# A change to a kernel

A Trainium2 kernel in Tile for eight cores. Each change is traced through the code before it is run; then its result is given, and at the end why.

## The inputs

From the reference program:

~~~python
kernel_name = 'mk_macaron_d1_jaxref_r8_f81ab6'
~~~

The reference program's inputs, by name, type and shape, before any split over the cores:

~~~text
L0_attn_x: bfloat16 [2, 1024, 128]
L0_attn_ln_g: bfloat16 [2, 128]
L0_attn_ln_b: bfloat16 [2, 128]
L0_attn_W_in: bfloat16 [2, 256, 128]
L0_attn_b_in: bfloat16 [2, 256]
L0_attn_W_h: bfloat16 [2, 128, 128]
L0_attn_b_h: bfloat16 [2, 128]
L0_attn_W_out: bfloat16 [2, 128, 128]
L0_attn_b_out: bfloat16 [2, 128]
L0_ffn_gate_w: bfloat16 [8, 128]
L0_ffn_expert_gate: bfloat16 [8, 352, 128]
L0_ffn_expert_up: bfloat16 [8, 352, 128]
L0_ffn_expert_down: bfloat16 [8, 128, 352]
L0_ffn_shared_gate: bfloat16 [352, 128]
L0_ffn_shared_up: bfloat16 [352, 128]
L0_ffn_shared_down: bfloat16 [128, 352]
~~~

## The kernel

This version passes the check below.

~~~python
from concourse import mybir, bass
AF = mybir.ActivationFunctionType
ALU = mybir.AluOpType
f32 = mybir.dt.float32
f16 = mybir.dt.float16
bf16 = mybir.dt.bfloat16
EPS = 1e-5
W = 40
N = 256 + W
K_IT = 13
E8 = 8
G = 4
BIG = 3.0e38
HC = [0, 128, 224]
TILES = [(0, 0), (1, W), (2, W + 128)]
def input_shard_spec():
    return {}
class K:
    pass
def groups():
    c = [0] + [2 * round(N * (i + 1) / G / 2) for i in range(G)]
    c[-1] = N
    return [(c[i], c[i + 1]) for i in range(G)]
def constants(k, tc):
    nc, sb = tc.nc, k.sb
    k.warm = sb.tile([128, 512], bf16, name="warm")
    nc.vector.memset(k.warm[:], 0.0)
    k.gwn = sb.tile([128, 128], bf16, name="gwn")
    nc.vector.memset(k.gwn[:], 0.0)
    k.rows = sb.tile([128, 128], bf16, name="rows")
    nc.vector.memset(k.rows[:], 0.0)
    k.xb = sb.tile([128, 3, 128], bf16, name="xb")
    nc.vector.memset(k.xb[:, 0, :], 0.0)
    k.idf = sb.tile([128, 128], f32, name="idf")
    nc.gpsimd.memset(k.idf[:], 1.0)
    nc.gpsimd.affine_select(out=k.idf[:], in_=k.idf[:], pattern=[[-1, 128]], compare_op=ALU.is_equal, fill=0.0, base=0, channel_multiplier=1)
    k.mhalf = sb.tile([128, 8], f32, name="mhalf")
    nc.gpsimd.memset(k.mhalf[:], -0.5)
    k.ones = sb.tile([128, N], f16, name="ones")
    nc.gpsimd.memset(k.ones[:], 1.0)
    masks = sb.tile([128, 8], f32, name="masks")
    nc.gpsimd.memset(masks[:], 0.5)
    nc.gpsimd.memset(masks[:, 0:1], 0.0)
    nc.gpsimd.memset(masks[:, 4:5], 0.0)
    k.masks = masks
def load(k, tc, ins):
    nc, sb = tc.nc, k.sb
    xf = ins["L0_attn_x"].rearrange("b t d -> (b t) d")
    apid = nc.scalar.partition_id()
    nc.scalar.dma_start(out=k.xb[0:W, 0, :], in_=xf[bass.ds((apid * 256 + 2048 - W) % 2048, W), :])
    nc.scalar.dma_start(out=k.xb[:, 1:3, :], in_=xf[bass.ds(apid * 256, 256), :].rearrange("(n p) d -> p n d", p=128))
    act = sb.tile([128, 1], f32, name="act")
    nc.scalar.activation(act[:], k.warm[:, 0:1], AF.Silu)
    eg = ins["L0_ffn_expert_gate"].rearrange("e h d -> (e h) d")
    eu = ins["L0_ffn_expert_up"].rearrange("e h d -> (e h) d")
    ed = ins["L0_ffn_expert_down"].rearrange("e d h -> (e d) h")
    k.egT = [sb.tile([128, 1, 1408], bf16, name="egT%d" % h) for h in range(2)]
    k.euT = [sb.tile([128, 1, 1408], bf16, name="euT%d" % h) for h in range(2)]
    k.edT = [sb.tile([128, 3, 512], bf16, name="edT%d" % h) for h in range(2)]
    k.nat = sb.tile([128, 6, 128], bf16, name="nat")
    k.sdn = sb.tile([128, 352], bf16, name="sdn")
    k.rnat = sb.tile([128, 8, 128], bf16, name="rnat")
    k.bo = sb.tile([128, 256], bf16, name="bo")
    T = nc.sync.dma_start_transpose
    for h in range(2):
        r = slice(h * 1408, (h + 1) * 1408)
        T(out=k.egT[h][:], in_=eg[r, :])
        if h == 0:
            nc.sync.dma_start(out=k.gwn[0:8, :], in_=ins["L0_ffn_gate_w"][:, :])
            for j, n in enumerate(("L0_ffn_shared_gate", "L0_ffn_shared_up")):
                nc.scalar.dma_start(out=k.nat[:, 3 * j : 3 * j + 2, :], in_=ins[n][0:256, :].rearrange("(c p) d -> p c d", p=128))
                nc.scalar.dma_start(out=k.nat[:, 3 * j + 2, :], in_=ins[n][224:352, :])
            nc.scalar.dma_start(out=k.sdn[:], in_=ins["L0_ffn_shared_down"][:, :])
        T(out=k.euT[h][:], in_=eu[r, :])
        r = slice(h * 512, (h + 1) * 512)
        T(out=k.edT[h][:, 0:2, :], in_=ed[r, 0:256])
        T(out=k.edT[h][:, 2:3, :], in_=ed[r, 224:352])
    nc.sync.dma_start(out=k.rows[0:2, :], in_=ins["L0_attn_ln_g"][:, :])
    nc.sync.dma_start(out=k.rows[2:4, :], in_=ins["L0_attn_ln_b"][:, :])
    nc.sync.dma_start(out=k.rows[4:6, :], in_=ins["L0_attn_b_h"][:, :])
    nc.sync.dma_start(out=k.rows[6:10, :], in_=ins["L0_attn_b_in"].rearrange("l (h p) -> (l h) p", p=128))
    nc.sync.dma_start(out=k.rnat[:, 0:4, :], in_=ins["L0_attn_W_in"].rearrange("l (h p) d -> p (l h) d", p=128))
    nc.sync.dma_start(out=k.rnat[:, 4:6, :], in_=ins["L0_attn_W_h"].rearrange("l p d -> p l d"))
    nc.sync.dma_start(out=k.rnat[:, 6:8, :], in_=ins["L0_attn_W_out"].rearrange("l p d -> p l d"))
    nc.sync.dma_start(out=k.bo[:], in_=ins["L0_attn_b_out"].rearrange("l d -> (l d)").unsqueeze(0).to_broadcast([128, 256]))
def prepare(k, tc):
    nc, sb, ps = tc.nc, k.sb, k.ps
    k.idb = sb.tile([128, 128], bf16, name="idb")
    nc.vector.tensor_copy(k.idb[:], k.idf[:])
    k.idh = sb.tile([128, 128], f16, name="idh")
    nc.vector.tensor_copy(k.idh[:], k.idf[:])
    k.id2 = sb.tile([128, 128], bf16, name="id2")
    nc.vector.tensor_scalar(out=k.id2[:], in0=k.idf[:], scalar1=2.0, scalar2=None, op0=ALU.mult)
    vpid = nc.vector.partition_id()
    k.mask = sb.tile([128, 1], f32, name="mask")
    nc.vector.tensor_copy(k.mask[:], k.masks[:, bass.ds(vpid, 1)])
    for _ in range(9):
        pw = ps.tile([128, 512], f32, name="pC", tag="pC")
        nc.tensor.matmul(pw[:], lhsT=k.warm[:, 0:128], rhs=k.warm[:], start=True, stop=True)
    gw = sb.tile([128, 8], f32, name="gw")
    pt = ps.tile([128, 128], bf16, name="pA", tag="pA")
    nc.tensor.transpose(pt[:], k.gwn[:], k.idb[:])
    nc.scalar.copy(gw[:], pt[:, 0:8])
    k.gw = gw[:]
def shared_weights(k, tc, part):
    nc, sb, ps = tc.nc, k.sb, k.ps
    if part == 0:
        k.sT = sb.tile([128, 6, 128], bf16, name="sT")
        for h, t in enumerate(("pA", "pB")):
            pt = ps.tile([128, 3, 128], bf16, name=t, tag=t)
            for j in range(3):
                nc.tensor.transpose(pt[:, j, :], k.nat[:, 3 * h + j, :], k.idb[:])
            nc.scalar.copy(k.sT[:, 3 * h : 3 * h + 3, :], pt[:])
        return
    pt = ps.tile([128, 3, 128], bf16, name="pC", tag="pC")
    for j in range(3):
        nc.tensor.transpose(pt[:, j, :], k.sdn[:, HC[j] : HC[j] + 128], k.idb[:])
    k.sdT = sb.tile([128, 3, 128], bf16, name="sdT")
    nc.vector.tensor_copy(k.sdT[:], pt[:])
    nc.vector.memset(k.sdT[0:32, 2, :], 0.0)
def rnn_weights(k, tc, part):
    nc, sb, ps = tc.nc, k.sb, k.ps
    if part == 0:
        k.cols = sb.tile([128, 10], f32, name="cols")
        k.lnb = sb.tile([128, 2], bf16, name="lnb")
        pt = ps.tile([128, 128], bf16, name="m", tag="m")
        nc.tensor.transpose(pt[:], k.rows[:], k.idb[:])
        nc.scalar.copy(k.cols[:], pt[:, 0:10])
        nc.scalar.copy(k.lnb[:], pt[:, 2:4])
        pt = ps.tile([128, 8, 128], bf16, name="m", tag="m")
        for j in range(8):
            nc.tensor.transpose(pt[:, j, :], k.rnat[:, j, :], k.idb[:])
        k.wT = sb.tile([128, 8, 128], bf16, name="wT")
        nc.scalar.copy(k.wT[:], pt[:])
        k.whT = k.wT[:, 4:8, :]
        k.bz = sb.tile([128, 4, 128], f16, name="bz")
        nc.gpsimd.memset(k.bz[:], 0.0)
    elif part == 1:
        pb = ps.tile([128, 4], f32, name="m", tag="m")
        for j in range(4):
            nc.tensor.matmul(pb[:, j : j + 1], lhsT=k.wT[:, j, :], rhs=k.lnb[:, j // 2 : j // 2 + 1], start=True, stop=True)
        k.win = sb.tile([128, 4, 128], f16, name="win")
        for l in range(2):
            nc.gpsimd.tensor_scalar(out=k.win[:, 2 * l : 2 * l + 2, :], in0=k.wT[:, 2 * l : 2 * l + 2, :], scalar1=k.cols[:, l : l + 1], scalar2=None, op0=ALU.mult)
        bias = sb.tile([128, 4], f32, name="bias")
        nc.scalar.copy(bias[:], pb[:])
        nc.gpsimd.tensor_tensor(out=bias[:], in0=bias[:], in1=k.cols[:, 6:10], op=ALU.add)
        for l in range(2):
            nc.gpsimd.tensor_tensor(out=bias[:, 2 * l + 1 : 2 * l + 2], in0=bias[:, 2 * l + 1 : 2 * l + 2], in1=k.cols[:, 4 + l : 5 + l], op=ALU.add)
        b3 = bias[:].unsqueeze(2)
        nc.gpsimd.tensor_copy(k.bz[:, :, 0:1], b3)
        nc.gpsimd.tensor_tensor(out=k.bz[:, :, 1:2], in0=b3, in1=k.bz[:, :, 0:1], op=ALU.subtract)
    else:
        k.bT = sb.tile([128, 4, 128], f16, name="bT")
        p = ps.tile([128, 4, 128], f16, name="m", tag="m")
        for j in range(4):
            nc.tensor.transpose(p[:, j, :], k.bz[:, j, :], k.idh[:])
        nc.scalar.copy(k.bT[:], p[:])
def norm_stats(k, tc, ap, s, o, name):
    nc = tc.nc
    st = k.wk.tile([128, 6], f32, name="bst", tag="bst")
    nc.vector.bn_stats(out=st[:], in_=ap)
    mv = k.sb.tile([128, 2], f32, name="mv_" + name)
    nc.vector.bn_aggr(out=mv[:], in_=st[:])
    return mv[:, 0:1], rsqrt(k, tc, mv[:, 1:2], s, o, name), mv[:, 1:2]
def rsqrt(k, tc, v, s, o, name, eng=None):
    nc = tc.nc
    vv = k.sb.tile([128, 1], f32, name="vv_" + name)
    r = k.sb.tile([128, 1], f32, name="rs_" + name)
    (eng or nc.vector).tensor_scalar(out=vv[:], in0=v, scalar1=s, scalar2=o, op0=ALU.mult, op1=ALU.add)
    k.last_pow = nc.gpsimd.tensor_tensor(out=r[:], in0=vv[:], in1=k.mhalf[:, 0:1], op=ALU.pow)
    return r[:]
def ffn(k, tc, aps, cols, Nc, ns, name, hook=None, res=None):
    nc = tc.nc
    sb, wk, ps = k.sb, k.wk, k.ps
    nt = len(aps)
    xT = sb.tile([128, Nc], f16, name="xT_" + name)
    xT32 = sb.tile([128, nt, 128], f32, name="xT32_" + name)
    lg = ps.tile([128, nt, 8], f32, name="acc", tag="acc")
    width = [(cols[i + 1] - cols[i]) if i + 1 < nt else 128 for i in range(nt)]
    xns = []
    for i, ap in enumerate(aps):
        xn = wk.tile([128, 128], f32, name="xn", tag="xn")
        nc.vector.tensor_scalar(out=xn[:], in0=ap, scalar1=ns[i][0], scalar2=ns[i][1], op0=ALU.subtract, op1=ALU.mult)
        xns.append(xn)
    for i in range(nt):
        t = "m" if i < 2 else "pC"
        pt = ps.tile([128, 128], f32, name=t, tag=t)
        nc.tensor.transpose(pt[:], xns[i][:], k.idf[:])
        nc.vector.tensor_copy(xT32[:, i, :], pt[:])
        nc.scalar.copy(xT[:, cols[i] : cols[i] + width[i]], pt[:, 0 : width[i]])
    for i in range(nt):
        nc.tensor.matmul(lg[:, i, :], lhsT=xT32[:, i, :], rhs=k.gw, start=True, stop=True)
    if hook:
        hook()
    lgs = wk.tile([128, nt, 8], f32, name="lgs_" + name, tag="lgs_" + name)
    nc.vector.tensor_copy(lgs[:], lg[:])
    mx = wk.tile([128, nt, 8], f32, name="mx_" + name, tag="mx_" + name)
    for i in range(nt):
        nc.vector.max(mx[:, i, :], lgs[:, i, :])
    sm = wk.tile([128, nt, 1], f32, name="sm_" + name, tag="sm_" + name)
    nc.vector.tensor_tensor(out=sm[:], in0=mx[:, :, 0:1], in1=mx[:, :, 1:2], op=ALU.add)
    z = wk.tile([128, nt, 8], f32, name="z_" + name, tag="z_" + name)
    nc.vector.scalar_tensor_tensor(out=z[:], in0=lgs[:], scalar=2.0, in1=sm[:].to_broadcast([128, nt, 8]), op0=ALU.mult, op1=ALU.subtract)
    th = wk.tile([128, nt, 8], f32, name="th_" + name, tag="th_" + name)
    nc.scalar.activation(th[:], z[:], AF.Tanh, scale=0.5)
    nc.vector.memset(mx[:, :, 2:8], BIG)
    rep = wk.tile([128, nt, 8], f32, name="rep_" + name, tag="rep_" + name)
    for i in range(nt):
        nc.vector.match_replace(rep[:, i, :], mx[:, i, :], lgs[:, i, :], -BIG)
    msk = wk.tile([128, nt, 8], f32, name="msk_" + name, tag="msk_" + name)
    nc.vector.tensor_tensor(out=msk[:], in0=rep[:], in1=lgs[:], op=ALU.not_equal)
    nc.vector.tensor_scalar(out=th[:], in0=th[:], scalar1=1.0, scalar2=0.5 / (1.0 + 1e-20), op0=ALU.add, op1=ALU.mult)
    comb = sb.tile([128, nt, 8], f16, name="comb_" + name)
    last = nc.vector.tensor_tensor(out=comb[:], in0=th[:], in1=msk[:], op=ALU.mult)
    if name == "f1":
        with tc.issue_after(last.ins):
            for h in range(2):
                nc.vector.memset(k.edT[h][0:32, 2, :], 0.0)
    xw = []
    for e in range(E8):
        pb = ps.tile([128, Nc], f32, name="m", tag="m")
        for i in range(nt):
            nc.tensor.matmul(pb[:, cols[i] : cols[i] + width[i]], lhsT=comb[:, i, e : e + 1].to_broadcast([128, 128]), rhs=k.idh[:, 0 : width[i]], start=True, stop=True)
        cb = wk.tile([128, Nc], f16, name="cb_" + name, tag="cb_" + name)
        nc.scalar.copy(cb[:], pb[:])
        t = sb.tile([128, Nc], f16, name="xw_%s%d" % (name, e))
        k.last_pool = (nc.vector if e == 0 else nc.gpsimd).tensor_tensor(out=t[:], in0=cb[:], in1=xT[:], op=ALU.mult)
        xw.append(t)
    acc = ps.tile([128, nt, 128], f32, name="acc", tag="acc")
    first = True
    if res is not None:
        for i in range(nt):
            nc.tensor.matmul(acc[:, i, :], lhsT=k.id2[:], rhs=res[i], start=(i == 0), stop=False, skip_group_check=True)
        first = False
    for e in [-1] + list(range(E8)):
        for j, h0 in enumerate(HC):
            if e < 0:
                gT, uT, dT, xu = k.sT[:, j, :], k.sT[:, 3 + j, :], k.sdT[:, j, :], xT
            else:
                o = (e % 4) * 352 + h0
                gT, uT, dT, xu = k.egT[e // 4][:, 0, o : o + 128], k.euT[e // 4][:, 0, o : o + 128], k.edT[e // 4][:, j, (e % 4) * 128 : (e % 4 + 1) * 128], xw[e]
            pg = ps.tile([128, Nc], f32, name="pA", tag="pA")
            pu = ps.tile([128, Nc], f32, name="pB", tag="pB")
            nc.tensor.matmul(pg[:], lhsT=gT, rhs=xT[:], start=True, stop=True)
            nc.tensor.matmul(pu[:], lhsT=uT, rhs=xu[:], start=True, stop=True)
            sg = k.wk8.tile([128, Nc], f16, name="sg_" + name, tag="sg_" + name)
            nc.scalar.activation(sg[:], pg[:], AF.Silu)
            hh = wk.tile([128, Nc], f16, name="hh_" + name, tag="hh_" + name)
            nc.vector.tensor_tensor(out=hh[:], in0=sg[:], in1=pu[:], op=ALU.mult)
            last = e == E8 - 1 and j == 2
            for i in range(nt):
                nc.tensor.matmul(acc[:, i, :], lhsT=hh[:, cols[i] : cols[i] + 128], rhs=dT, start=(first and i == 0), stop=last, skip_group_check=True)
            first = False
        if name == "f1" and e in (3, 4, 6):
            rnn_weights(k, tc, (3, 4, 6).index(e))
    return acc
def rnn(k, tc, l, xnT, hook):
    nc = tc.nc
    sb, wk, ps = k.sb, k.wk, k.ps
    wu, wv, wh, bu, bT = k.win[:, 2 * l, :], k.win[:, 2 * l + 1, :], k.whT[:, l, :], k.bT[:, 2 * l, :], k.bT[:, 2 * l + 1, :]
    gr = groups()
    H = [sb.tile([128, N + 2], f16, name="H%d_%d" % (l, i)) for i in range(2)]
    for i in range(2):
        nc.gpsimd.memset(H[i][:, 0:2], 0.0)
    g = [sb.tile([128, e - s], f16, name="g%d_%d" % (l, i)) for i, (s, e) in enumerate(gr)]
    a = [sb.tile([128, e - s + 2], f16, name="a%d_%d" % (l, i)) for i, (s, e) in enumerate(gr)]
    for i in range(1, G):
        nc.gpsimd.memset(a[i][:, 0:2], 0.0)
    for i, (s, e) in enumerate(gr):
        n = e - s
        pu = ps.tile([128, n], f32, name="m", tag="m")
        nc.tensor.matmul(pu[:], lhsT=bu, rhs=k.ones[:, 0:n], start=True, stop=False)
        nc.tensor.matmul(pu[:], lhsT=wu, rhs=xnT[:, s:e], start=False, stop=True)
        t = wk.tile([128, n], f16, name="tg%d" % i, tag="tg%d" % i)
        nc.scalar.activation(t[:], pu[:], AF.Tanh, scale=0.5)
        o = W if i == 0 else 0
        if o:
            nc.vector.tensor_scalar(out=g[i][:, 0:o], in0=t[:, 0:o], scalar1=1.0, scalar2=k.mask[:, 0:1], op0=ALU.add, op1=ALU.mult)
        nc.vector.tensor_scalar(out=g[i][:, o:n], in0=t[:, o:n], scalar1=0.5, scalar2=0.5, op0=ALU.mult, op1=ALU.add)
        nc.vector.tensor_scalar(out=a[i][:, 2 : 2 + n], in0=t[:], scalar1=-0.5, scalar2=0.5, op0=ALU.mult, op1=ALU.add)
    tags = ["pA", "pB", "pC", "m"]
    for it in range(K_IT):
        if it == 2:
            hook(last)
        src, dst = H[(it + 1) % 2], H[it % 2]
        for gi, (s, e) in enumerate(gr):
            n = e - s
            p = ps.tile([128, n], f32, name=tags[gi], tag=tags[gi])
            nc.tensor.matmul(p[:], lhsT=bT, rhs=k.ones[:, 0:n], start=True, stop=False)
            nc.tensor.matmul(p[:], lhsT=wv, rhs=xnT[:, s:e], start=False, stop=(it == 0))
            if it:
                nc.tensor.matmul(p[:], lhsT=wh, rhs=src[:, 1 + s : 1 + e], start=False, stop=True)
            c = wk.tile([128, n], f16, name="c%d" % gi, tag="c%d" % gi)
            last = nc.scalar.activation(c[:], p[:], AF.Tanh)
            nc.vector.tensor_tensor(out=dst[:, 2 + s : 2 + e], in0=c[:], in1=g[gi][:], op=ALU.mult)
            o = 0 if gi == 0 else 1
            v = dst[:, 2 + s - o : 2 + e]
            nc.vector.tensor_tensor_scan(out=v, data0=a[gi][:, 2 - o : 2 + n], data1=v, initial=0.0, op0=ALU.mult, op1=ALU.add)
    return H[(K_IT - 1) % 2]
def kernel(tc, ins, outs):
    nc = tc.nc
    out = outs[0]
    k = K()
    with tc.sbuf_pool(name="sb", bufs=1) as sb, tc.sbuf_pool(name="wk", bufs=3) as wk, tc.sbuf_pool(name="wk8", bufs=8) as wk8, tc.psum_pool(name="ps2", bufs=2) as ps2, tc.psum_pool(name="ps1", bufs=1) as ps1:
        k.sb, k.wk, k.wk8 = sb, wk, wk8
        class PS:
            def tile(self, shape, dt, name, tag):
                return (ps1 if tag in ("acc", "pC") else ps2).tile(shape, dt, name=name, tag=tag)
        k.ps = ps = PS()
        E = mybir.EngineType
        tl = lambda t: [t[:, i, :] for i in range(3)]
        c3 = [c for _, c in TILES]
        region = tc.manual_schedule(engines={E.PE, E.Activation, E.DVE, E.SP, E.Pool})
        region.__enter__()
        constants(k, tc)
        load(k, tc, ins)
        prepare(k, tc)
        ns = [norm_stats(k, tc, ap, 1.0, EPS, "a%d" % i) for i, ap in enumerate(tl(k.xb))]
        shared_weights(k, tc, 0)
        def hook():
            shared_weights(k, tc, 1)
            region.__exit__(None, None, None)
        acc = ffn(k, tc, tl(k.xb), c3, N, ns, "f1", hook, tl(k.xb))
        mine = sb.tile([128, 2, 128], bf16, name="mine")
        every = sb.tile([128, 8, 2, 128], bf16, name="every")
        tc.no_sync_barrier()
        with tc.collective(replica_groups=[list(range(8))], shared_outs=[every[:]], sems=1) as cc:
            (recv,) = cc.sems
            x1 = sb.tile([128, 3, 128], f32, name="x1")
            y = sb.tile([128, 3, 128], f32, name="y0")
            src = tl(acc)
            for l in range(2):
                xnT = sb.tile([128, N], f16, name="xnT%d" % l)
                ns = [norm_stats(k, tc, src[i], *((1.0 + EPS, 4.0 * EPS * EPS) if l == 0 else (1.0, EPS)), "b%d%d" % (l, i)) for i in range(3)]
                for i, c0 in TILES:
                    xn = wk.tile([128, 128], f16, name="xnh", tag="xnh")
                    nc.vector.tensor_scalar(out=xn[:], in0=src[i], scalar1=ns[i][0], scalar2=ns[i][1], op0=ALU.subtract, op1=ALU.mult)
                    pt = ps.tile([128, 128], f16, name="m", tag="m")
                    nc.tensor.transpose(pt[:], xn[:], k.idh[:])
                    w = W if i == 0 else 128
                    nc.scalar.copy(xnT[:, c0 : c0 + w], pt[:, 0:w])
                yb = sb.tile([128, 3, 128], f32, name="yb%d" % l)
                last_pow = k.last_pow.ins
                def residual(last_act):
                    with tc.issue_after(last_pow), tc.issue_after(last_act.ins):
                        residual_ops()
                def residual_ops():
                    bo = k.bo[:, l * 128 : (l + 1) * 128].unsqueeze(1).to_broadcast([128, 3, 128])
                    if l == 0:
                        for i in range(3):
                            nmu = sb.tile([128, 1], f32, name="nmu%d" % i)
                            r = rsqrt(k, tc, ns[i][2], 1.0, 4.0 * EPS, "y%d" % i, nc.gpsimd)
                            nc.gpsimd.tensor_tensor(out=nmu[:], in0=ns[i][0], in1=r, op=ALU.mult)
                            nc.gpsimd.tensor_scalar(out=nmu[:], in0=nmu[:], scalar1=-1.0, scalar2=None, op0=ALU.mult)
                            nc.scalar.activation(y[:, i, :], src[i], AF.Identity, scale=r, bias=nmu[:])
                        nc.scalar.mul(x1[:], acc[:], 0.5)
                        nc.gpsimd.tensor_tensor(out=yb[:], in0=y[:], in1=bo, op=ALU.add)
                    else:
                        nc.gpsimd.tensor_tensor(out=yb[:], in0=yn[:], in1=x1[:], op=ALU.add)
                        nc.gpsimd.tensor_tensor(out=yb[:], in0=yb[:], in1=bo, op=ALU.add)
                if l == 1:
                    yn = sb.tile([128, 3, 128], f32, name="yn")
                    for i in range(3):
                        nc.scalar.copy(yn[:, i, :], src[i])
                H = rnn(k, tc, l, xnT, residual)
                po = []
                for i, c0 in TILES:
                    if l == 1 and i == 0:
                        continue
                    p = ps.tile([128, 128], f32, name="po", tag=["pC", "pA", "pB"][i])
                    nc.tensor.matmul(p[:], lhsT=k.idf[:], rhs=yb[:, i, :], start=True, stop=False)
                    nc.tensor.matmul(p[:], lhsT=H[:, 2 + c0 : 2 + c0 + 128], rhs=k.whT[:, 2 + l, :], start=False, stop=True)
                    po.append(p[:])
                src = po
            ns = [norm_stats(k, tc, po[i], 1.0, EPS, "c%d" % i) for i in range(2)]
            acc = ffn(k, tc, po, [0, 128], 256, ns, "f2")
            x2 = sb.tile([128, 2, 128], f32, name="x2")
            for i in range(2):
                nc.scalar.copy(x2[:, i, :], po[i])
            nc.vector.scalar_tensor_tensor(out=mine[:], in0=acc[:, 0:2, :], scalar=0.5, in1=x2[:], op0=ALU.mult, op1=ALU.add)
            cc.remote_dma_broadcast_einops(every[:], mine[:], remote_sem=recv, repeat="R p t d -> S p R t d")
            cc.wait_inc(recv, 16, acquire=[every[:]])
        nc.sync.dma_start(out=out.rearrange("b t d -> (b t) d").rearrange("(r n p) d -> p r n d", n=2, p=128), in_=every[:])
~~~

## The check

Each version is built for the chip and then run in the instruction-level simulator with its race detector on. The run must end, and the outputs must be finite and agree with the reference within bounds. A version can fail by a data race, a semaphore race, a deadlock, NaN or inf, wrong values, a read of memory that it has not written, or a refusal by the build. The simulator fills memory that was never written with NaN and refuses most reads of bytes that still belong to an earlier tile. Tile gives a tile its slot at its first write; tiles of one tag take their slots in the order in which the code first writes them, while other ready work may be reordered; a deadlock over slots is found when the kernel is built.

## Change 1, to the kernel above

~~~diff
--- before.py
+++ after.py
@@ -89,13 +89,15 @@
     nc.vector.tensor_copy(k.idb[:], k.idf[:])
     k.idh = sb.tile([128, 128], f16, name="idh")
     nc.vector.tensor_copy(k.idh[:], k.idf[:])
+    k.id2h = sb.tile([128, 128], f16, name="id2h")
+    nc.vector.tensor_scalar(out=k.id2h[:], in0=k.idf[:], scalar1=2.0, scalar2=None, op0=ALU.mult)
     k.id2 = sb.tile([128, 128], bf16, name="id2")
     nc.vector.tensor_scalar(out=k.id2[:], in0=k.idf[:], scalar1=2.0, scalar2=None, op0=ALU.mult)
     vpid = nc.vector.partition_id()
     k.mask = sb.tile([128, 1], f32, name="mask")
     nc.vector.tensor_copy(k.mask[:], k.masks[:, bass.ds(vpid, 1)])
     for _ in range(9):
-        pw = ps.tile([128, 512], f32, name="pC", tag="pC")
+        pw = ps.tile([128, 512], f32, name="pB", tag="pB")
         nc.tensor.matmul(pw[:], lhsT=k.warm[:, 0:128], rhs=k.warm[:], start=True, stop=True)
     gw = sb.tile([128, 8], f32, name="gw")
     pt = ps.tile([128, 128], bf16, name="pA", tag="pA")
@@ -112,7 +114,7 @@
                 nc.tensor.transpose(pt[:, j, :], k.nat[:, 3 * h + j, :], k.idb[:])
             nc.scalar.copy(k.sT[:, 3 * h : 3 * h + 3, :], pt[:])
         return
-    pt = ps.tile([128, 3, 128], bf16, name="pC", tag="pC")
+    pt = ps.tile([128, 3, 128], bf16, name="pB", tag="pB")
     for j in range(3):
         nc.tensor.transpose(pt[:, j, :], k.sdn[:, HC[j] : HC[j] + 128], k.idb[:])
     k.sdT = sb.tile([128, 3, 128], bf16, name="sdT")
@@ -136,6 +138,8 @@
         k.bz = sb.tile([128, 4, 128], f16, name="bz")
         nc.gpsimd.memset(k.bz[:], 0.0)
     elif part == 1:
+        k.wo2 = sb.tile([128, 128], bf16, name="wo2")
+        nc.gpsimd.tensor_scalar(out=k.wo2[:], in0=k.whT[:, 3, :], scalar1=2.0, scalar2=None, op0=ALU.mult)
         pb = ps.tile([128, 4], f32, name="m", tag="m")
         for j in range(4):
             nc.tensor.matmul(pb[:, j : j + 1], lhsT=k.wT[:, j, :], rhs=k.lnb[:, j // 2 : j // 2 + 1], start=True, stop=True)
@@ -156,13 +160,43 @@
         for j in range(4):
             nc.tensor.transpose(p[:, j, :], k.bz[:, j, :], k.idh[:])
         nc.scalar.copy(k.bT[:], p[:])
-def norm_stats(k, tc, ap, s, o, name):
-    nc = tc.nc
-    st = k.wk.tile([128, 6], f32, name="bst", tag="bst")
-    nc.vector.bn_stats(out=st[:], in_=ap)
-    mv = k.sb.tile([128, 2], f32, name="mv_" + name)
-    nc.vector.bn_aggr(out=mv[:], in_=st[:])
-    return mv[:, 0:1], rsqrt(k, tc, mv[:, 1:2], s, o, name), mv[:, 1:2]
+def norm_T(k, tc, aps, s, o, dt, evac, name, tags):
+    nc, sb, wk, ps = tc.nc, k.sb, k.wk, k.ps
+    n = len(aps)
+    ident = k.idf if dt == f32 else k.idh
+    mv = sb.tile([128, n, 2], f32, name="mv_" + name)
+    st = [wk.tile([128, 6], f32, name="bst%d" % i, tag="bst%d" % i) for i in range(n)]
+    parts = [range(0, n - 1), range(n - 1, n)]
+    rs = []
+    vv = []
+    xc = [wk.tile([128, 128], dt, name="xc%d_%s" % (i, name), tag="xc%d_%s" % (i, dt)) for i in range(n)]
+    def center(i):
+        nc.vector.tensor_scalar(out=xc[i][:], in0=aps[i], scalar1=mv[:, i, 0:1], scalar2=None, op0=ALU.subtract)
+    def shift(j):
+        p = parts[j]
+        v = sb.tile([128, len(p)], f32, name="vv%d_%s" % (j, name))
+        nc.vector.tensor_scalar(out=v[:], in0=mv[:, p[0] : p[-1] + 1, 1], scalar1=s, scalar2=o, op0=ALU.mult, op1=ALU.add)
+        r = sb.tile([128, len(p)], f32, name="rs%d_%s" % (j, name))
+        k.last_pow = nc.gpsimd.tensor_tensor(out=r[:], in0=v[:], in1=k.mhalf[:, 0 : len(p)], op=ALU.pow)
+        rs.extend(r[:, q : q + 1] for q in range(len(p)))
+    for i in parts[0]:
+        nc.vector.bn_stats(out=st[i][:], in_=aps[i])
+    for i in parts[0]:
+        nc.vector.bn_aggr(out=mv[:, i, :], in_=st[i][:])
+    nc.vector.bn_stats(out=st[n - 1][:], in_=aps[n - 1])
+    shift(0)
+    nc.vector.bn_aggr(out=mv[:, n - 1, :], in_=st[n - 1][:])
+    center(0)
+    shift(1)
+    for i in range(1, n):
+        center(i)
+    for i in range(n):
+        d = wk.tile([128, 128], dt, name="dg%d_%s" % (i, name), tag="dg%d_%s" % (i, dt))
+        nc.vector.tensor_scalar(out=d[:], in0=ident[:], scalar1=rs[i], scalar2=None, op0=ALU.mult)
+        pt = ps.tile([128, 128], f32, name=tags[i], tag=tags[i])
+        nc.tensor.matmul(pt[:], lhsT=xc[i][:], rhs=d[:], start=True, stop=True)
+        evac(i, pt)
+    return mv
 def rsqrt(k, tc, v, s, o, name, eng=None):
     nc = tc.nc
     vv = k.sb.tile([128, 1], f32, name="vv_" + name)
@@ -170,29 +204,21 @@
     (eng or nc.vector).tensor_scalar(out=vv[:], in0=v, scalar1=s, scalar2=o, op0=ALU.mult, op1=ALU.add)
     k.last_pow = nc.gpsimd.tensor_tensor(out=r[:], in0=vv[:], in1=k.mhalf[:, 0:1], op=ALU.pow)
     return r[:]
-def ffn(k, tc, aps, cols, Nc, ns, name, hook=None, res=None):
+def ffn(k, tc, aps, cols, Nc, name, hook, res):
     nc = tc.nc
     sb, wk, ps = k.sb, k.wk, k.ps
     nt = len(aps)
     xT = sb.tile([128, Nc], f16, name="xT_" + name)
     xT32 = sb.tile([128, nt, 128], f32, name="xT32_" + name)
-    lg = ps.tile([128, nt, 8], f32, name="acc", tag="acc")
     width = [(cols[i + 1] - cols[i]) if i + 1 < nt else 128 for i in range(nt)]
-    xns = []
-    for i, ap in enumerate(aps):
-        xn = wk.tile([128, 128], f32, name="xn", tag="xn")
-        nc.vector.tensor_scalar(out=xn[:], in0=ap, scalar1=ns[i][0], scalar2=ns[i][1], op0=ALU.subtract, op1=ALU.mult)
-        xns.append(xn)
-    for i in range(nt):
-        t = "m" if i < 2 else "pC"
-        pt = ps.tile([128, 128], f32, name=t, tag=t)
-        nc.tensor.transpose(pt[:], xns[i][:], k.idf[:])
+    def evac(i, pt):
         nc.vector.tensor_copy(xT32[:, i, :], pt[:])
         nc.scalar.copy(xT[:, cols[i] : cols[i] + width[i]], pt[:, 0 : width[i]])
+    norm_T(k, tc, aps, 1.0, EPS, f32, evac, name, ["m", "m", "pA"])
+    lg = ps.tile([128, nt, 8], f32, name="pA", tag="pA")
     for i in range(nt):
         nc.tensor.matmul(lg[:, i, :], lhsT=xT32[:, i, :], rhs=k.gw, start=True, stop=True)
-    if hook:
-        hook()
+    hook()
     lgs = wk.tile([128, nt, 8], f32, name="lgs_" + name, tag="lgs_" + name)
     nc.vector.tensor_copy(lgs[:], lg[:])
     mx = wk.tile([128, nt, 8], f32, name="mx_" + name, tag="mx_" + name)
@@ -228,11 +254,7 @@
         k.last_pool = (nc.vector if e == 0 else nc.gpsimd).tensor_tensor(out=t[:], in0=cb[:], in1=xT[:], op=ALU.mult)
         xw.append(t)
     acc = ps.tile([128, nt, 128], f32, name="acc", tag="acc")
-    first = True
-    if res is not None:
-        for i in range(nt):
-            nc.tensor.matmul(acc[:, i, :], lhsT=k.id2[:], rhs=res[i], start=(i == 0), stop=False, skip_group_check=True)
-        first = False
+    res(acc)
     for e in [-1] + list(range(E8)):
         for j, h0 in enumerate(HC):
             if e < 0:
@@ -250,8 +272,7 @@
             nc.vector.tensor_tensor(out=hh[:], in0=sg[:], in1=pu[:], op=ALU.mult)
             last = e == E8 - 1 and j == 2
             for i in range(nt):
-                nc.tensor.matmul(acc[:, i, :], lhsT=hh[:, cols[i] : cols[i] + 128], rhs=dT, start=(first and i == 0), stop=last, skip_group_check=True)
-            first = False
+                nc.tensor.matmul(acc[:, i, :], lhsT=hh[:, cols[i] : cols[i] + 128], rhs=dT, start=False, stop=last, skip_group_check=True)
         if name == "f1" and e in (3, 4, 6):
             rnn_weights(k, tc, (3, 4, 6).index(e))
     return acc
@@ -267,9 +288,11 @@
     a = [sb.tile([128, e - s + 2], f16, name="a%d_%d" % (l, i)) for i, (s, e) in enumerate(gr)]
     for i in range(1, G):
         nc.gpsimd.memset(a[i][:, 0:2], 0.0)
-    for i, (s, e) in enumerate(gr):
+    tags = ["pA", "pA", "m", "m"]
+    def gates(i):
+        s, e = gr[i]
         n = e - s
-        pu = ps.tile([128, n], f32, name="m", tag="m")
+        pu = ps.tile([128, n], f32, name="pB", tag="pB")
         nc.tensor.matmul(pu[:], lhsT=bu, rhs=k.ones[:, 0:n], start=True, stop=False)
         nc.tensor.matmul(pu[:], lhsT=wu, rhs=xnT[:, s:e], start=False, stop=True)
         t = wk.tile([128, n], f16, name="tg%d" % i, tag="tg%d" % i)
@@ -279,13 +302,20 @@
             nc.vector.tensor_scalar(out=g[i][:, 0:o], in0=t[:, 0:o], scalar1=1.0, scalar2=k.mask[:, 0:1], op0=ALU.add, op1=ALU.mult)
         nc.vector.tensor_scalar(out=g[i][:, o:n], in0=t[:, o:n], scalar1=0.5, scalar2=0.5, op0=ALU.mult, op1=ALU.add)
         nc.vector.tensor_scalar(out=a[i][:, 2 : 2 + n], in0=t[:], scalar1=-0.5, scalar2=0.5, op0=ALU.mult, op1=ALU.add)
-    tags = ["pA", "pB", "pC", "m"]
+    def scan(it, gi):
+        (s, e), dst = gr[gi], H[it % 2]
+        o = 0 if gi == 0 else 1
+        v = dst[:, 2 + s - o : 2 + e]
+        nc.vector.tensor_tensor_scan(out=v, data0=a[gi][:, 2 - o : 2 + e - s], data1=v, initial=0.0, op0=ALU.mult, op1=ALU.add)
+    prev = None
     for it in range(K_IT):
         if it == 2:
             hook(last)
         src, dst = H[(it + 1) % 2], H[it % 2]
         for gi, (s, e) in enumerate(gr):
             n = e - s
+            if it == 0:
+                gates(gi)
             p = ps.tile([128, n], f32, name=tags[gi], tag=tags[gi])
             nc.tensor.matmul(p[:], lhsT=bT, rhs=k.ones[:, 0:n], start=True, stop=False)
             nc.tensor.matmul(p[:], lhsT=wv, rhs=xnT[:, s:e], start=False, stop=(it == 0))
@@ -294,19 +324,20 @@
             c = wk.tile([128, n], f16, name="c%d" % gi, tag="c%d" % gi)
             last = nc.scalar.activation(c[:], p[:], AF.Tanh)
             nc.vector.tensor_tensor(out=dst[:, 2 + s : 2 + e], in0=c[:], in1=g[gi][:], op=ALU.mult)
-            o = 0 if gi == 0 else 1
-            v = dst[:, 2 + s - o : 2 + e]
-            nc.vector.tensor_tensor_scan(out=v, data0=a[gi][:, 2 - o : 2 + n], data1=v, initial=0.0, op0=ALU.mult, op1=ALU.add)
+            if prev:
+                scan(*prev)
+            prev = (it, gi)
+    scan(*prev)
     return H[(K_IT - 1) % 2]
 def kernel(tc, ins, outs):
     nc = tc.nc
     out = outs[0]
     k = K()
-    with tc.sbuf_pool(name="sb", bufs=1) as sb, tc.sbuf_pool(name="wk", bufs=3) as wk, tc.sbuf_pool(name="wk8", bufs=8) as wk8, tc.psum_pool(name="ps2", bufs=2) as ps2, tc.psum_pool(name="ps1", bufs=1) as ps1:
+    with tc.sbuf_pool(name="sb", bufs=1) as sb, tc.sbuf_pool(name="wk", bufs=3) as wk, tc.sbuf_pool(name="wk8", bufs=8) as wk8, tc.psum_pool(name="ps2", bufs=2) as ps2, tc.psum_pool(name="ps1", bufs=1) as ps1, tc.psum_pool(name="ps3", bufs=3) as ps3:
         k.sb, k.wk, k.wk8 = sb, wk, wk8
         class PS:
             def tile(self, shape, dt, name, tag):
-                return (ps1 if tag in ("acc", "pC") else ps2).tile(shape, dt, name=name, tag=tag)
+                return {"acc": ps1, "pB": ps3}.get(tag, ps2).tile(shape, dt, name=name, tag=tag)
         k.ps = ps = PS()
         E = mybir.EngineType
         tl = lambda t: [t[:, i, :] for i in range(3)]
@@ -316,12 +347,14 @@
         constants(k, tc)
         load(k, tc, ins)
         prepare(k, tc)
-        ns = [norm_stats(k, tc, ap, 1.0, EPS, "a%d" % i) for i, ap in enumerate(tl(k.xb))]
         shared_weights(k, tc, 0)
         def hook():
+            region.__exit__(None, None, None)
             shared_weights(k, tc, 1)
-            region.__exit__(None, None, None)
-        acc = ffn(k, tc, tl(k.xb), c3, N, ns, "f1", hook, tl(k.xb))
+        def res(acc):
+            for i in range(3):
+                nc.tensor.matmul(acc[:, i, :], lhsT=k.id2[:], rhs=k.xb[:, i, :], start=(i == 0), stop=False, skip_group_check=True)
+        acc = ffn(k, tc, tl(k.xb), c3, N, "f1", hook, res)
         mine = sb.tile([128, 2, 128], bf16, name="mine")
         every = sb.tile([128, 8, 2, 128], bf16, name="every")
         tc.no_sync_barrier()
@@ -330,55 +363,59 @@
             x1 = sb.tile([128, 3, 128], f32, name="x1")
             y = sb.tile([128, 3, 128], f32, name="y0")
             src = tl(acc)
+            region = tc.manual_schedule(engines={E.DVE})
+            region.__enter__()
             for l in range(2):
                 xnT = sb.tile([128, N], f16, name="xnT%d" % l)
-                ns = [norm_stats(k, tc, src[i], *((1.0 + EPS, 4.0 * EPS * EPS) if l == 0 else (1.0, EPS)), "b%d%d" % (l, i)) for i in range(3)]
-                for i, c0 in TILES:
-                    xn = wk.tile([128, 128], f16, name="xnh", tag="xnh")
-                    nc.vector.tensor_scalar(out=xn[:], in0=src[i], scalar1=ns[i][0], scalar2=ns[i][1], op0=ALU.subtract, op1=ALU.mult)
-                    pt = ps.tile([128, 128], f16, name="m", tag="m")
-                    nc.tensor.transpose(pt[:], xn[:], k.idh[:])
+                def evac(i, pt):
                     w = W if i == 0 else 128
-                    nc.scalar.copy(xnT[:, c0 : c0 + w], pt[:, 0:w])
-                yb = sb.tile([128, 3, 128], f32, name="yb%d" % l)
+                    nc.scalar.copy(xnT[:, TILES[i][1] : TILES[i][1] + w], pt[:, 0:w])
+                so = (1.0 + EPS, 4.0 * EPS * EPS) if l == 0 else (1.0, EPS)
+                mv = norm_T(k, tc, src, *so, f16, evac, "l%d" % l, ["m", "m", "pA"])
                 last_pow = k.last_pow.ins
+                hl = [sb.tile([128, 3, 128], f16, name="yb%d_%d" % (l, i)) for i in range(2)]
                 def residual(last_act):
                     with tc.issue_after(last_pow), tc.issue_after(last_act.ins):
                         residual_ops()
                 def residual_ops():
                     bo = k.bo[:, l * 128 : (l + 1) * 128].unsqueeze(1).to_broadcast([128, 3, 128])
+                    yb = sb.tile([128, 3, 128], f32, name="yb%d" % l)
                     if l == 0:
                         for i in range(3):
                             nmu = sb.tile([128, 1], f32, name="nmu%d" % i)
-                            r = rsqrt(k, tc, ns[i][2], 1.0, 4.0 * EPS, "y%d" % i, nc.gpsimd)
-                            nc.gpsimd.tensor_tensor(out=nmu[:], in0=ns[i][0], in1=r, op=ALU.mult)
+                            r = rsqrt(k, tc, mv[:, i, 1:2], 1.0, 4.0 * EPS, "y%d" % i, nc.gpsimd)
+                            nc.gpsimd.tensor_tensor(out=nmu[:], in0=mv[:, i, 0:1], in1=r, op=ALU.mult)
                             nc.gpsimd.tensor_scalar(out=nmu[:], in0=nmu[:], scalar1=-1.0, scalar2=None, op0=ALU.mult)
                             nc.scalar.activation(y[:, i, :], src[i], AF.Identity, scale=r, bias=nmu[:])
                         nc.scalar.mul(x1[:], acc[:], 0.5)
                         nc.gpsimd.tensor_tensor(out=yb[:], in0=y[:], in1=bo, op=ALU.add)
                     else:
+                        yn = sb.tile([128, 3, 128], f32, name="yn")
+                        for i in range(3):
+                            nc.scalar.copy(yn[:, i, :], src[i])
                         nc.gpsimd.tensor_tensor(out=yb[:], in0=yn[:], in1=x1[:], op=ALU.add)
                         nc.gpsimd.tensor_tensor(out=yb[:], in0=yb[:], in1=bo, op=ALU.add)
-                if l == 1:
-                    yn = sb.tile([128, 3, 128], f32, name="yn")
-                    for i in range(3):
-                        nc.scalar.copy(yn[:, i, :], src[i])
+                    nc.gpsimd.tensor_copy(hl[0][:], yb[:])
+                    nc.gpsimd.tensor_tensor(out=hl[1][:], in0=yb[:], in1=hl[0][:], op=ALU.subtract)
                 H = rnn(k, tc, l, xnT, residual)
                 po = []
-                for i, c0 in TILES:
-                    if l == 1 and i == 0:
-                        continue
-                    p = ps.tile([128, 128], f32, name="po", tag=["pC", "pA", "pB"][i])
-                    nc.tensor.matmul(p[:], lhsT=k.idf[:], rhs=yb[:, i, :], start=True, stop=False)
+                for i, c0 in TILES[l:]:
+                    p = ps.tile([128, 128], f32, name="pB", tag="pB")
+                    for j in range(2):
+                        nc.tensor.matmul(p[:], lhsT=k.idh[:], rhs=hl[j][:, i, :], start=(j == 0), stop=False)
                     nc.tensor.matmul(p[:], lhsT=H[:, 2 + c0 : 2 + c0 + 128], rhs=k.whT[:, 2 + l, :], start=False, stop=True)
                     po.append(p[:])
                 src = po
-            ns = [norm_stats(k, tc, po[i], 1.0, EPS, "c%d" % i) for i in range(2)]
-            acc = ffn(k, tc, po, [0, 128], 256, ns, "f2")
-            x2 = sb.tile([128, 2, 128], f32, name="x2")
-            for i in range(2):
-                nc.scalar.copy(x2[:, i, :], po[i])
-            nc.vector.scalar_tensor_tensor(out=mine[:], in0=acc[:, 0:2, :], scalar=0.5, in1=x2[:], op0=ALU.mult, op1=ALU.add)
+            def hook():
+                region.__exit__(None, None, None)
+            def res(acc):
+                for i in range(2):
+                    c0 = TILES[i + 1][1]
+                    for j in range(2):
+                        nc.tensor.matmul(acc[:, i, :], lhsT=k.id2h[:], rhs=hl[j][:, i + 1, :], start=(i + j == 0), stop=False, skip_group_check=True)
+                    nc.tensor.matmul(acc[:, i, :], lhsT=H[:, 2 + c0 : 2 + c0 + 128], rhs=k.wo2[:], start=False, stop=False, skip_group_check=True)
+            acc = ffn(k, tc, po, [0, 128], 256, "f2", hook, res)
+            nc.vector.tensor_scalar(out=mine[:], in0=acc[:], scalar1=0.5, scalar2=None, op0=ALU.mult)
             cc.remote_dma_broadcast_einops(every[:], mine[:], remote_sem=recv, repeat="R p t d -> S p R t d")
             cc.wait_inc(recv, 16, acquire=[every[:]])
         nc.sync.dma_start(out=out.rearrange("b t d -> (b t) d").rearrange("(r n p) d -> p r n d", n=2, p=128), in_=every[:])
~~~

### Trace

**Step 1. The diff in order.**
- `prepare`: new `k.id2h` (f16, 2·identity); warm-up `pw` moves from tag `pC` to `pB`.
- `shared_weights` part 1: `pt` moves from `pC` to `pB`.
- `rnn_weights` part 1: new `k.wo2`, bf16, 2·`whT[:, 3, :]`, on gpsimd.
- `norm_stats` becomes `norm_T`: centre, then a matmul against diag(rs) in place of a transpose; tags `m`, `m`, `pA`.
- `ffn`: `lg` moves from `acc` to `pA`; `hook` and `res` are always called; `start` is False in the expert loop.
- `rnn`: gate tiles move from `m` to `pB` and into trip 0; `tags` become `pA, pA, m, m`; each scan is delayed by one group.
- Pools: `ps3` with 3 buffers for `pB`; `pC` is gone.
- `hook` exits the region before `shared_weights(1)`; `res` for f1 is a closure.
- `kernel`: a second manual region on DVE; `yb` is split into `hl[0]` and `hl[1]`; the `yn` copies move into `residual_ops`; `po` takes tag `pB`; f2 gets its own `res`; `x2` is removed.

**Step 2. Do the PSUM banks fit?** `ps2` holds `pA` and `m`, 2 each, which is 4. `ps1` holds `acc`, 1. `ps3` holds `pB`, 3. The sum is 8, and the Trainium skill's PSUM page gives 8 banks per partition. The largest tile is `pw`, 512 f32, which is 2 KiB. The space fits exactly, with no spare.

**Step 3. Is the `norm_T` matmul a scaled transpose?** `pt[m, n] = sum_k xc[k, m] * d[k, n]`, and `d` is diagonal with `rs[n]`, so the result is `xc[n, m] * rs[n]`. For n = 3, `parts` is {0, 1} and {2}; for n = 2 it is {0} and {1}. `rs` is extended by `shift(0)` and then `shift(1)`, so it follows tile order. Each `mv` slice read by `shift(j)` or `center(i)` is written by an earlier `bn_aggr`: `center(0)` and `shift(0)` follow the aggregates of part 0, and `shift(1)` follows the last one.

Can an f16 diagonal overflow? The `l == 0` offset is 4e-10, so the largest `rs` is 1/2e-5 = 50000, below the f16 maximum of 65504. It stays finite.

**Step 4. Accumulation flags.** In f1, `res` starts at `i == 0` and clears the bits of the whole bank; tiles 1 and 2 find clear bits and overwrite. In f2, `start=(i + j == 0)` holds only for (0, 0). (0, 1) adds, then `H @ wo2` adds, and (1, 0) overwrites on clear bits. After that the experts add. Half the sum is `hl0 + hl1 + H·Wout + 0.5·ffn`, which is the old `x2 + 0.5·acc`. The arithmetic agrees.

**Step 5. New names and operands.** `k.wo2` reads `k.whT`, set in part 0, which runs at e = 3, before part 1 at e = 4. Both operands are in SBUF, so gpsimd may touch them. `k.id2h` comes from `idf`, on DVE. `hl` is written in `residual_ops` at trip 2 and read after `rnn` returns. For `res` in f2, `hl` and `H` are the bindings left by `l = 1`. No name lacks a writer.

**Step 6. Slots in f1.** `pA` is written in this order: the `gw` transpose, `sT` half 0, the norm tile for i = 2, `lg`. The third needs the `gw` copy done and the fourth needs the `sT` copy done; both copies stand earlier in code order. `m` takes two norm tiles. The nine `pw` tiles on `pB` have no readers and turn over on PE writes alone. `sT` half 1 and the `sdT` tile each have a copy directly behind. Nothing here waits on a later instruction.

**Step 7. Slots in the `l = 0` recurrence.** `src` is `acc`, its own bank. `gates(0)` to `gates(3)` each take one `pB` tile whose only reader is the tanh into `t`. Four tiles over three slots turn over freely: the fourth needs only the first tanh. On exit, `TILES[0:]` gives i = 0, 1, 2, so three `po` tiles of tag `pB` are written, and all stay referenced through `src = po`. All three `pB` slots are now held.

**Step 8. When are those three released in `l = 1`?** Their readers are `bn_stats` and `center` in `norm_T`, and the moved lines in `residual_ops`:
`nc.scalar.copy(yn[:, i, :], src[i])`.
At that call `src` still names the `l = 0` tiles, because `src = po` runs only after `rnn` returns. A slot is free only after every accessor, so it waits for the `yn` copies.

When are the copies issued? `if it == 2: hook(last)` calls `residual`, with `tc.issue_after(last_act.ins)`. At that moment `last` is the tanh of trip 1, group 3. The copies are on the same engine, ACT, so each gets an edge behind that tanh and cannot be moved ahead of it.

**Step 9. What must run before that tanh?** In trip 0, group 0 of `l = 1`, `gates(0)` executes
`pu = ps.tile([128, n], f32, name="pB", tag="pB")`
and its first matmul needs a `pB` slot. All three hold `po` tiles 0, 1 and 2. Following the chain:
- the `pu` matmul waits for the release of `po[0]`;
- the release waits for the copy `yn[:, 0, :]`;
- the copy waits for the tanh of trip 1, group 3;
- that tanh reads `p`, whose third matmul reads `src[:, 1 + s : 1 + e]`, which is H from trip 0;
- that H is `c * g[gi]`, and `g[3]` comes from the tanh of `gates(3)`'s `pu`, which follows `gates(0)`'s `pu` in the `pB` order.

The chain closes on itself. Could a slot be free through some other route? `l = 0` writes three `po` tiles, `ps3` has three buffers, and no other pool serves `pB`. Could the copies be early, as in the old code? The old block `if l == 1: yn = ...` before `rnn` is the one the diff deletes. The cycle holds on every schedule.

**Step 10. The remaining places.** In trips 0 and up, `tags` puts groups 0 and 1 on `pA` and 2 and 3 on `m`, two slots each, and every `p` is read by its own tanh; this turns over. The delayed scan: at (it, 0) the scan of (it−1, 3) is emitted after the multiply into the other H buffer. The matmul for group 3 at `it` reads columns up to `e`, written by scans already emitted by then. Group 0's matmul reads columns 1 to `e0`; the scan of group 0 ran a trip earlier. Group 1's scan starts one column back, at `1 + s`, which the scan of group 0 finished beforehand. In f2 the two `l = 1` `po` tiles are read only by `norm_T`, since `x2` is gone, so they release early.

**Step 11. Weighing.** The arithmetic, the flags, the bank count and the first `rnn` all close. The one fault is in the second `rnn`: its gate tiles need `pB` slots held by tiles whose last reader is ordered behind those same gates. It is certain, not schedule-dependent, and lies in slot assignment, so it should be met while the kernel is being built. The forecast is a deadlock.

Verdict before the run: it deadlocks (chance of passing: 4 in 100).

### Result

The version deadlocked.

~~~text
concourse.bass_interp.DeadlockException: Deadlock detected!
Tile pB_1310 (needed by I-1311, InstMatmult from kernel.py::296) is waiting for a slot of tag 'pB' (without tag= or offset=, a tile's tag is its name) of pool 'ps3' (bufs=3); all of that tag's slots are held by pB_1241, pB_1245, pB_1249.
Tile pA_1407 (needed by I-1408, InstMatmult from kernel.py::320) is waiting for a slot of tag 'pA' (without tag= or offset=, a tile's tag is its name) of pool 'ps2' (bufs=2); all of that tag's slots are held by pA_1366, pA_1374.
Tile m_1423 (needed by I-1424, InstMatmult from kernel.py::320) is waiting for a slot of tag 'm' (without tag= or offset=, a tile's tag is its name) of pool 'ps2' (bufs=2); all of that tag's slots are held by m_1382, m_1390.
If the tiles on a line above must be live at the same time, raise bufs= for their tag or give some of them another tag.
Core 0, ins I-1312, InstMatmult from kernel.py::297 deadlocked waiting for instruction I-1311, InstMatmult from kernel.py::296 to start in instruction I-1312
Core 0, ins I-1314, InstActivation from kernel.py::299 deadlocked waiting for instruction I-1312, InstMatmult from kernel.py::297 to complete in instruction I-1314
Core 0, ins I-1315, InstTensorScalarPtr from kernel.py::302 deadlocked waiting for instruction I-1314, InstActivation from kernel.py::299 to complete in instruction I-1315
Core 0, ins I-1316, InstTensorScalarPtr from kernel.py::303 deadlocked waiting for instruction I-1314, InstActivation from kernel.py::299 to complete in instruction I-1316
Core 0, ins I-1316, InstTensorScalarPtr from kernel.py::303 deadlocked waiting for instruction I-1315, InstTensorScalarPtr from kernel.py::302 to start in instruction I-1316
Core 0, ins I-1317, InstTensorScalarPtr from kernel.py::304 deadlocked waiting for instruction I-1314, InstActivation from kernel.py::299 to complete in instruction I-1317
[cut]
~~~

## Trying a fix

Step 9 found this cycle. `pB_1310`, written by I-1311, is the first gate tile of the second `rnn`; `pB_1241`, `pB_1245` and `pB_1249` are the three `po` tiles. The `pA` and `m` lines likely follow from it. The `yn` copies must precede `rnn`.

~~~diff
--- before.py
+++ after.py
@@ -391,11 +391,12 @@
                         nc.gpsimd.tensor_tensor(out=yb[:], in0=y[:], in1=bo, op=ALU.add)
                     else:
-                        yn = sb.tile([128, 3, 128], f32, name="yn")
-                        for i in range(3):
-                            nc.scalar.copy(yn[:, i, :], src[i])
                         nc.gpsimd.tensor_tensor(out=yb[:], in0=yn[:], in1=x1[:], op=ALU.add)
                         nc.gpsimd.tensor_tensor(out=yb[:], in0=yb[:], in1=bo, op=ALU.add)
                     nc.gpsimd.tensor_copy(hl[0][:], yb[:])
                     nc.gpsimd.tensor_tensor(out=hl[1][:], in0=yb[:], in1=hl[0][:], op=ALU.subtract)
+                if l == 1:
+                    yn = sb.tile([128, 3, 128], f32, name="yn")
+                    for i in range(3):
+                        nc.scalar.copy(yn[:, i, :], src[i])
                 H = rnn(k, tc, l, xnT, residual)
                 po = []
~~~

Outside `residual`, the copies carry no edge behind a tanh and need the finished `po` tiles, not the gates. With `bn_stats` and `center` also done, all three `pB` slots come free before the gates. No bank and no SBUF tile is added. In f2 the two `po` tiles have only `norm_T` as reader, and `acc` is released by the first `residual`. The remaining risk is a hidden fault in f2 or in the DVE region, neither of which the deadlocked run proved. Chance of passing: 88 in 100.

The patched version passed the check.

The run confirms that the build's deadlock is gone and that f2 and the DVE region pass; it was not on a chip. The patch cures the fault, giving up the `yn` copies' deferral. "The `yn` copies must precede `rnn`" asks too much: it is enough that one of the three copies is not ordered behind an instruction that needs the gate tiles, such as the tanh of trip 1, group 3. `gates(0)` needs one slot, not all three, and the later gate tiles can reuse it. No other place needs mending.

## Why change 1 failed

The rule comes from the Tile model: a slot of a tag is free only when every accessor of the tile holding it is done.

The passing kernel was protected by the place of the `yn` copies, before `rnn` and without the edge. Its tags alone would not have saved it: `po[0]` held the only `pC` slot, which group 2 of trip 0 needs before the group 3 tanh of trip 1.

On a chip. The build stops while the instructions are being ordered, so no program exists and nothing reaches a chip.

The trace in hindsight. The forecast of the trace was right, and by the true cause. Steps 7 to 9 decided it. Recounted: banks 4 + 1 + 3 = 8; the `rs` bound 1/2e-5 = 50000, below 65504; `last` at `it == 2` is trip 1, group 3. The patched version's pass bears out the checks in steps 3, 4, 5 and 10 as far as the simulator goes, since those lines are unchanged there. None of these steps rested on left-out lines.

To carry over. When a change moves a reader of a tile behind an ordering edge such as `tc.issue_after`, list the later tiles of that tag that are first written before the edge's source instruction. If that instruction depends on any of them and the tiles held behind the edge fill all `bufs` slots, the slots form a cycle.
